# A change to a kernel

A Trainium2 kernel in Tile for eight cores. Each change is traced through the code before it is run; then its result is given, and at the end why.

## The inputs

From the reference program:

~~~python
kernel_name = 'mk_decoder_postln_d1_seqx_r4_370b8a'
~~~

The reference program's inputs, by name, type and shape, before any split over the cores:

~~~text
x: bfloat16 [2, 512, 1024]
ctx_4096: bfloat16 [2, 1024, 1024]
L0_attn_w_q: bfloat16 [1024, 4096]
L0_attn_w_k: bfloat16 [1024, 1024]
L0_attn_w_v: bfloat16 [1024, 1024]
L0_attn_w_o: bfloat16 [4096, 1024]
L0_attn_w_lq: bfloat16 [1024, 256]
L0_attn_w_lk: bfloat16 [256, 4096]
L0_attn_w_lv: bfloat16 [1024, 4096]
L0_attn_w_lo: bfloat16 [4096, 1024]
L0_xattn_x1_scale: bfloat16 [1]
L0_xattn_x1_zp: bfloat16 [1]
L0_xattn_x2_scale: bfloat16 [1]
L0_xattn_x2_zp: bfloat16 [1]
L0_ffn_weight: bfloat16 [1024, 1024]
~~~

## The kernel

This version passes the check below.

~~~python
import numpy as np
import ml_dtypes
import concourse.bass as bass
import concourse.tile as tile
from concourse import mybir
from concourse.libnrt import PhysicalAddress, get_dma_mask_from_physical, logical_to_physical_core_id
BF = mybir.dt.bfloat16
F32 = mybir.dt.float32
ALU = mybir.AluOpType
ACTF = mybir.ActivationFunctionType
AX = mybir.AxisListType
MAGIC = 12582912.0
GROUPS = [list(range(8))]
ALL = ("core_a", "core_b", "hbm")
def input_shard_spec():
    return {
        "ctx_4096": ("core_a", None, None),
        "L0_attn_w_q": (None, ALL),
        "L0_attn_w_k": (None, ALL),
        "L0_attn_w_v": (None, ALL),
        "L0_attn_w_o": (ALL, None),
        "L0_attn_w_lk": (None, ALL),
        "L0_attn_w_lv": (None, ALL),
        "L0_attn_w_lo": (ALL, None),
    }
def _constants():
    bf = ml_dtypes.bfloat16
    ident = np.eye(128, dtype=np.float32)
    i = np.arange(128)
    mask = np.zeros((128, 512), np.float32)
    mask[:, 384:] = np.where(i[None, :] > i[:, None], -1e30, 0.0)
    sel = np.zeros((128, 8, 128), np.float32)
    for r in range(8):
        for p in range(16):
            for tu in range(8):
                sel[r * 16 + p, tu, tu * 16 + p] = 1.0
    inv = 1.0 / 10000.0 ** (np.arange(0, 128, 2, dtype=np.float32) / 128.0)
    fr = np.outer(np.arange(512, dtype=np.float32), inv)
    emb = np.concatenate([fr, fr], -1).T
    cos = np.cos(emb)
    sin = np.sin(emb)
    sin[:64] *= -1.0
    sc = 1.0 / np.sqrt(128.0)
    sin = np.roll(sin, 64, 0)
    rope = np.stack([cos * sc, sin * sc, cos, sin], 1)
    cst = np.concatenate(
        [ident, mask, sel.reshape(128, 1024), rope.reshape(128, 2048)], 1
    )
    return cst.astype(np.float32).astype(bf)
def kernel(tc: tile.TileContext, ins: dict, outs: list) -> None:
    nc = tc.nc
    out = outs[0]
    x = ins["x"]
    cst_d = nc.inline_tensor(_constants(), name="cst")
    pid = nc.gpsimd.partition_id()
    import contextlib
    with contextlib.ExitStack() as st:
        cp = st.enter_context(tc.tile_pool(name="const", bufs=1))
        wk = st.enter_context(tc.tile_pool(name="work", bufs=2))
        ps = st.enter_context(tc.tile_pool(name="psum", bufs=2, space=bass.MemoryType.PSUM))
        def one(shape, name, dt=BF, tag=None):
            return cp.tile(shape, dt, name=name, tag=tag or name, bufs=1)
        cst = one([128, 640], "cst_sb")
        ident = cst[:, 0:128]
        mask = cst[:, 128:640]
        xs = [one([128, 1024], f"x0_{i}") for i in range(4)]
        warm = one([128, 512], "warm")
        nc.vector.memset(warm[:], 0.0)
        nc.scalar.dma_start(out=cst[:, 0:128], in_=cst_d[:, 0:128])
        for i in range(4):
            eng = nc.scalar if i == 2 else nc.sync
            eng.dma_start(out=xs[i][:], in_=x[0, i * 128 : (i + 1) * 128, :])
        wq = one([128, 8, 512], "wq")
        wqr = ins["L0_attn_w_q"].rearrange("(k p) n -> p k n", p=128)
        nc.scalar.dma_start(out=wq[:, :, 0:256], in_=wqr[:, :, 0:256])
        wkk = one([128, 8, 128], "wkk")
        nc.sync.dma_start(out=wkk[:], in_=ins["L0_attn_w_k"].rearrange("(k p) n -> p k n", p=128))
        xown = one([128, 1024], "xown")
        xv = x.rearrange("b (tu c p) d -> b c tu p d", c=4, p=16)
        nc.gpsimd.dma_start(
            out=xown[:],
            in_=xv[bass.ds(pid // 4, 1), bass.ds(pid % 4, 1), :, :, :].rearrange("b c tu p d -> (b c tu) p d"),
        )
        x1own = one([128, 512], "x1own")
        nc.gpsimd.dma_start(
            out=x1own[:],
            in_=x[1, :, :].rearrange("(i p) (g d) -> i g p d", p=128, g=2)[
                bass.ds(pid // 2, 1), bass.ds(pid % 2, 1), :, :
            ].rearrange("i g p d -> (i g p) d"),
        )
        wown = one([128, 1024], "wown")
        nc.gpsimd.dma_start(
            out=wown[:],
            in_=ins["L0_ffn_weight"].rearrange("(c p) n -> c p n", p=128)[bass.ds(pid, 1), :, :].rearrange(
                "c p n -> (c p) n"
            ),
        )
        nc.gpsimd.dma_start(out=cst[:, 128:640], in_=cst_d[:, 128:640])
        scl_b = one([128, 4], "sclb")
        for i, n in enumerate(["L0_xattn_x1_scale", "L0_xattn_x1_zp", "L0_xattn_x2_scale", "L0_xattn_x2_zp"]):
            nc.gpsimd.dma_start(out=scl_b[:, i : i + 1], in_=ins[n][:].partition_broadcast(128))
        rope = one([128, 4, 512], "rope")
        nc.scalar.dma_start(out=rope[:], in_=cst_d[:, 1664:3712].rearrange("p (a n) -> p a n", a=4))
        wlq = one([128, 8, 256], "wlq")
        nc.sync.dma_start(out=wlq[:], in_=ins["L0_attn_w_lq"].rearrange("(k p) n -> p k n", p=128))
        nc.sync.dma_start(out=wq[:, :, 256:512], in_=wqr[:, :, 256:512])
        wv = one([128, 8, 128], "wv")
        nc.sync.dma_start(out=wv[:], in_=ins["L0_attn_w_v"].rearrange("(k p) n -> p k n", p=128))
        wlv = [one([128, 4, 512], f"wlv{i}") for i in range(2)]
        wlvr = ins["L0_attn_w_lv"].rearrange("(k p) n -> p k n", p=128)
        for i in range(2):
            nc.sync.dma_start(out=wlv[i][:], in_=wlvr[:, 4 * i : 4 * i + 4, :])
        wlk = one([128, 2, 512], "wlk")
        nc.sync.dma_start(out=wlk[:], in_=ins["L0_attn_w_lk"].rearrange("(k p) n -> p k n", p=128))
        lqmine = one([128, 256], "lqmine")
        lqall = one([128, 8, 256], "lqall")
        wmine = one([128, 2], "wmine")
        wall = one([128, 8, 2], "wall")
        xT0 = one([128, 8, 512], "xT0")
        xT1mine = one([128, 4, 128], "xT1mine")
        xT1 = one([128, 4, 2, 4, 128], "xT1")
        qT = [one([128, 4, 512], f"qT{b}") for b in range(2)]
        kT = [one([128, 512], f"kT{b}") for b in range(2)]
        lkT = [one([128, 4, 512], f"lkT{b}") for b in range(2)]
        vv = [one([128, 4, 128], f"v{b}") for b in range(2)]
        lvv = [one([128, 4, 512], f"lv{b}") for b in range(2)]
        aT = [one([128, 8, 2, 2, 64], f"aT{t}") for t in range(4)]
        recv = [[one([128, 1024], f"rc{t}_{u}") for u in range(2)] for t in range(3)]
        pieces = [slice(0, 512), slice(512, 768), slice(768, 1024)]
        width = [512, 256, 256]
        recv3 = [one([128, 2 * w], f"rc3_{i}") for i, w in enumerate(width)]
        coll_scope = contextlib.ExitStack()
        coll = coll_scope.enter_context(
            tc.collective(
                replica_groups=GROUPS,
                shared_outs=[lqall[:], xT1[:], wall[:]] + [r[:] for rt in recv + [recv3] for r in rt],
                sems=12,
            )
        )
        sems = coll.sems
        def transpose_into(dst, src, split=False, hold=None, early=False):
            n = src.shape[-1] // 128
            if early:
                pt = ps.tile([128, 8, 128], BF, name="xp", tag="s", bufs=4)
            else:
                pt = ps.tile([128, 8, 128], BF, name="xp", tag="pp")
            for k in range(n):
                tp = nc.tensor.transpose(pt[:, k, :], src[:, k * 128 : (k + 1) * 128], ident)
                if k == 0 and hold:
                    after(tp, hold)
            d = n // 2 if split else n
            marks["xT"] = nc.vector.tensor_copy(out=dst[:, 0:d, :], in_=pt[:, 0:d, :])
            if split:
                nc.scalar.copy(out=dst[:, d:n, :], in_=pt[:, d:n, :])
        def xr(b, k):
            return xT0[:, k, :] if b == 0 else xT1[:, :, k // 4, k % 4, :]
        def xl(b, k, i):
            return xT0[:, k, i * 128 : (i + 1) * 128] if b == 0 else xT1[:, i, k // 4, k % 4, :]
        def keep_warm(n, lhsT, rhs, key=None):
            scr = ps.tile([128, 512], F32, name="scr", tag="pp")
            for i in range(n):
                mm = nc.tensor.matmul(scr[:], lhsT=lhsT, rhs=rhs, start=True, stop=True)
                if key:
                    after(mm, key)
        def mm_acc(o, pairs, hold=None):
            n = len(pairs)
            for i, (l, r) in enumerate(pairs):
                mm = nc.tensor.matmul(o, lhsT=l, rhs=r, start=i == 0, stop=i == n - 1)
                if i == 0 and hold:
                    after(mm, hold)
                marks["mm"] = mm
        marks = {}
        def after(inst, key):
            tc.add_manual_dep(
                inst.ins,
                marks[key].ins.name,
                mybir.DependencyInfo(mybir.DependencyClass.NoSync, mybir.DependencyReason.DATA),
                reason="spread side work",
            )
        def own_lq():
            xoT = one([128, 8, 128], "xoT")
            transpose_into(xoT[:], xown, hold="mm")
            for m in range(2):
                pp = ps.tile([128, 512], F32, name="pp", tag="pp")
                mm_acc(pp[:, 0:128], [(wlq[:, k, m * 128 : (m + 1) * 128], xoT[:, k, :]) for k in range(8)])
                nc.vector.tensor_copy(out=lqmine[:, m * 128 : (m + 1) * 128], in_=pp[:, 0:128])
            inc = coll.remote_dma_broadcast_einops(
                lqall[:], lqmine[:], remote_sem=sems[0], repeat="R p f -> S p R f"
            )
            marks["lq"] = coll.last_trigger
            coll.wait_inc(sems[0], inc, acquire=[lqall[:]])
        def own_wmax():
            for m in range(2):
                red = nc.vector.tensor_reduce(
                    out=wmine[:, m : m + 1], in_=wown[:, m * 512 : (m + 1) * 512],
                    axis=AX.X, op=ALU.max, apply_absolute_value=True,
                )
                after(red, "rope")
            inc = coll.remote_dma_broadcast_einops(
                wall[:], wmine[:], remote_sem=sems[10], repeat="R p f -> S p R f"
            )
            coll.wait_inc(sems[10], inc, acquire=[wall[:]])
        def rope_out(dst, pp, scaled, b, t1_engine=None):
            raw = wk.tile([128, 512], BF, name="raw", tag="raw", bufs=4)
            t1 = wk.tile([128, 512], BF, name="t1", tag="t1", bufs=3)
            t2 = wk.tile([128, 512], BF, name="t2", tag="t2", bufs=3)
            nc.scalar.copy(out=raw[:], in_=pp)
            c = 0 if scaled else 2
            (t1_engine or nc.gpsimd).tensor_mul(out=t1[:], in0=raw[:], in1=rope[:, c, :])
            if b == 0:
                for o, i in ((slice(0, 64), slice(64, 128)), (slice(64, 128), slice(0, 64))):
                    nc.vector.tensor_mul(out=t2[o, :], in0=raw[i, :], in1=rope[i, c + 1, :])
                sw = t2
            else:
                nc.vector.tensor_mul(out=t2[:], in0=raw[:], in1=rope[:, c + 1, :])
                sw = wk.tile([128, 512], BF, name="sw", tag="sw", bufs=3)
                nc.sync.dma_start(out=sw[0:64, :], in_=t2[64:128, :])
                marks["sw"] = nc.sync.dma_start(out=sw[64:128, :], in_=t2[0:64, :])
            marks["rope"] = nc.vector.tensor_add(out=dst, in0=t1[:], in1=sw[:])
        def transpose_x():
            keep_warm(6, warm[:, 0:128], warm[:])
            for i in range(4):
                transpose_into(xT0[:, :, i * 128 : (i + 1) * 128], xs[i], i == 3, None, True)
        def share_x1():
            transpose_into(xT1mine[:], x1own, hold="mm")
            inc = coll.remote_dma_broadcast_einops(
                xT1[:].rearrange("p i g k f -> p (i g) (k f)"), xT1mine[:].rearrange("p k f -> p (k f)"),
                remote_sem=sems[11], repeat="R p f -> S p R f",
            )
            marks["x1"] = coll.last_trigger
            coll.wait_inc(sems[11], inc, acquire=[xT1[:]])
        def proj_psum(b):
            if b == 0:
                return ps.tile([128, 512], F32, name="s", tag="s", bufs=4)
            return ps.tile([128, 512], F32, name="pp", tag="pp")
        def proj_k(b):
            pp = proj_psum(b)
            mm_acc(pp[:], [(wkk[:, k, :], xr(b, k)) for k in range(8)])
            rope_out(kT[b][:], pp[:], False, b)
        def proj_q(b, h):
            pp = proj_psum(b)
            mm_acc(pp[:], [(wq[:, k, h * 128 : (h + 1) * 128], xr(b, k)) for k in range(8)])
            rope_out(qT[b][:, h, :], pp[:], True, b)
        def proj_v(b):
            pv = ps.tile([128, 4, 128], F32, name="pp", tag="pp")
            for i in range(4):
                mm_acc(pv[:, i, :], [(xl(b, k, i), wv[:, k, :]) for k in range(8)])
            nc.scalar.copy(out=vv[b][:], in_=pv[:])
        def proj_lv(b, i, hold=None):
            pp = ps.tile([128, 512], F32, name="pp", tag="pp")
            mm_acc(pp[:], [(xl(b, k, i), wlv[k // 4][:, k % 4, :]) for k in range(8)], hold)
            nc.scalar.copy(out=lvv[b][:, i, :], in_=pp[:])
        def latent_k(b):
            lqv = lqall[:, 4 * b : 4 * b + 4, 0:256].rearrange("p c (m tu q) -> p m tu c q", m=2, tu=8)
            for h in range(4):
                pp = proj_psum(b)
                mm_acc(pp[:], [(wlk[:, m, h * 128 : (h + 1) * 128], lqv[:, m]) for m in range(2)])
                rope_out(lkT[b][:, h, :], pp[:], False, b, nc.vector if (b, h) == (0, 0) else None)
            marks["lk", b] = marks["mm"]
        def attention(b, t, hold=None):
            n = (t + 1) * 128
            for hp in range(2):
                pv = ps.tile([128, 2, 2, 128], F32, name="pv", tag="pv", bufs=1)
                for hh in range(2):
                    h = hp * 2 + hh
                    s = [ps.tile([128, 512], F32, name="s", tag="s", bufs=4) for y in range(2)]
                    qt = qT[b][:, h, t * 128 : (t + 1) * 128]
                    for y in range(2):
                        kk = kT[b][:, 0:n] if y == 0 else lkT[b][:, h, 0:n]
                        marks["pe", b, t, h] = nc.tensor.matmul(s[y][:, 0:n], lhsT=qt, rhs=kk, start=True, stop=True)
                        if hold:
                            after(marks["pe", b, t, h], hold)
                    nm = wk.tile([128, 2], F32, name="nm", tag="nm", bufs=4)
                    sn = wk.tile([128, 2, 512], F32, name="sn", tag="sn", bufs=3)
                    for y in range(2):
                        nc.vector.tensor_tensor_reduce(
                            out=sn[:, y, 0:n], in0=s[y][:, 0:n], in1=mask[:, 512 - n : 512], scale=-1.0,
                            scalar=3.0e38, op0=ALU.add, op1=ALU.min, accum_out=nm[:, y : y + 1],
                        )
                    p = wk.tile([128, 2, 512], BF, name="p", tag="p", bufs=3)
                    sm = wk.tile([128, 2], F32, name="sm", tag="sm", bufs=4)
                    rs = wk.tile([128, 2], F32, name="rs", tag="rs", bufs=4)
                    for y in range(2):
                        marks["act", b, t, h] = nc.scalar.activation(
                            out=p[:, y, 0:n], in_=sn[:, y, 0:n], func=ACTF.Exp,
                            bias=nm[:, y : y + 1], scale=-1.0, accum_out=sm[:, y : y + 1],
                        )
                    nc.vector.reciprocal(out=rs[:], in_=sm[:])
                    marks["pool"] = nc.gpsimd.tensor_scalar(
                        out=p[:, 0, 0:n], in0=p[:, 0, 0:n], scalar1=rs[:, 0:1], scalar2=0.0, op0=ALU.mult, op1=ALU.add
                    )
                    nc.vector.tensor_scalar(
                        out=p[:, 1, 0:n], in0=p[:, 1, 0:n], scalar1=rs[:, 1:2], scalar2=None, op0=ALU.mult
                    )
                    pt = ps.tile([128, 2, 512], BF, name="tp", tag="pt", bufs=1)
                    for y in range(2):
                        for j in range(t + 1):
                            nc.tensor.transpose(
                                pt[:, y, j * 128 : (j + 1) * 128], p[:, y, j * 128 : (j + 1) * 128], ident
                            )
                    pts = wk.tile([128, 2, 512], BF, name="pts", tag="pts", bufs=3)
                    marks["dve", b, t, h] = nc.vector.tensor_copy(out=pts[:, :, 0:n], in_=pt[:, :, 0:n])
                    for y in range(2):
                        mm_acc(
                            pv[:, y, hh, :],
                            [
                                (
                                    vv[b][:, j, :] if y == 0 else lvv[b][:, j, h * 128 : (h + 1) * 128],
                                    pts[:, y, j * 128 : (j + 1) * 128],
                                )
                                for j in range(t + 1)
                            ],
                        )
                for y in range(2):
                    nc.scalar.copy(
                        out=aT[t][:, 4 * y + 2 * hp : 4 * y + 2 * hp + 2, :, b, :],
                        in_=pv[:, y].rearrange("p h (u q) -> p h u q", u=2),
                    )
        held = []
        def oproj(t, hold={}):
            for u in range(2):
                os_ = wk.tile([128, 1024], BF, name="os", tag="os", bufs=3)
                for nh in range(2):
                    pp = ps.tile([128, 512], F32, name="pp", tag="pp")
                    for k in range(8):
                        mm = nc.tensor.matmul(
                            pp[:], lhsT=aT[t][:, k, u].rearrange("p b q -> p (b q)"),
                            rhs=wo[:, k, nh * 512 : (nh + 1) * 512], start=k == 0, stop=k == 7,
                        )
                        if k == 0 and (u, nh) in hold:
                            held.append((mm, hold[u, nh]))
                    nc.scalar.copy(out=os_[:, nh * 512 : (nh + 1) * 512], in_=pp[:])
                sem = sems[1 + 2 * t + u]
                inc = coll.remote_dma_broadcast_einops(
                    recv[t][u][:], os_[:], remote_sem=sem, rearrange="R (S p) n -> S (R p) n"
                )
                coll.wait_inc(sem, inc, acquire=[recv[t][u][:]])
        def oproj_last():
            for i, w in enumerate(width):
                os_ = wk.tile([128, 1024], BF, name="os", tag="os", bufs=3)
                for u in range(2):
                    pp = ps.tile([128, 512], F32, name="pp", tag="pp")
                    mm_acc(
                        pp[:, 0:w],
                        [(aT[3][:, k, u].rearrange("p b q -> p (b q)"), wo[:, k, pieces[i]]) for k in range(8)],
                    )
                    dst = os_[:, u * w : (u + 1) * w]
                    if u == 1 and i > 1:
                        nc.vector.tensor_copy(out=dst, in_=pp[:, 0:w])
                    else:
                        nc.scalar.copy(out=dst, in_=pp[:, 0:w])
                inc = coll.remote_dma_broadcast_einops(
                    recv3[i][:], os_[:, 0 : 2 * w], remote_sem=sems[7 + i], rearrange="R (S p) n -> S (R p) n"
                )
                coll.wait_inc(sems[7 + i], inc, acquire=[recv3[i][:]])
            return os_
        transpose_x()
        proj_q(0, 0)
        proj_q(0, 1)
        proj_k(0)
        own_lq()
        proj_q(0, 2)
        share_x1()
        proj_q(0, 3)
        wo = one([128, 8, 1024], "wo")
        for i, n in enumerate(["L0_attn_w_o", "L0_attn_w_lo"]):
            wr = ins[n].rearrange("(k p) n -> p k n", p=128)
            for j in range(2):
                ld = nc.gpsimd.dma_start(out=wo[:, 4 * i + 2 * j : 4 * i + 2 * j + 2, :], in_=wr[:, 2 * j : 2 * j + 2, :])
                after(ld, "x1")
        sel = one([128, 8, 128], "sel")
        ld = nc.gpsimd.dma_start(out=sel[:], in_=cst_d[:, 640:1664].rearrange("p (a m) -> p a m", a=8))
        after(ld, "x1")
        proj_v(0)
        latent_k(0)
        proj_lv(0, 0)
        proj_lv(0, 1, ("lk", 0))
        proj_k(1)
        marks["k1"] = marks["mm"]
        attention(0, 0, "k1")
        own_wmax()
        proj_lv(0, 2)
        attention(0, 1)
        latent_k(1)
        proj_q(1, 0)
        proj_q(1, 1)
        attention(0, 2)
        proj_lv(0, 3)
        proj_q(1, 2)
        proj_q(1, 3)
        attention(0, 3)
        proj_v(1)
        proj_lv(1, 0)
        attention(1, 0)
        ctx = [one([128, 4, 1024], "ctx0", tag="xT0"), one([128, 4, 1024], "ctx1", tag="wq")]
        cr = ins["ctx_4096"][0].rearrange("(k p) n -> p k n", p=128)
        for k in range(8):
            marks["ld"] = nc.sync.dma_start(out=ctx[k // 4][:, k % 4, :], in_=cr[:, k, :])
            after(marks["ld"], "sw")
        wfr = ins["L0_ffn_weight"].rearrange("(k p) n -> p k n", p=128)
        wfp = [one([128, 2, 1024], f"wf{i}", tag=tg) for i, tg in enumerate(["lkT0", "lv0", "qT0", "rope"])]
        wfk = [wfp[k // 2][:, k % 2, :] for k in range(8)]
        for k in range(8):
            marks["ld"] = nc.sync.dma_start(out=wfk[k], in_=wfr[:, k, :])
            after(marks["ld"], "sw")
        scl = one([128, 4], "scl", F32, tag="lqmine")
        nc.vector.tensor_copy(out=scl[:], in_=scl_b[:])
        rcs = one([128, 2], "rcs", F32)
        nc.vector.reciprocal(out=rcs[:, 0:1], in_=scl[:, 0:1])
        nc.vector.reciprocal(out=rcs[:, 1:2], in_=scl[:, 2:3])
        s12 = one([128, 1], "s12", F32)
        nc.vector.tensor_mul(out=s12[:], in0=scl[:, 0:1], in1=scl[:, 2:3])
        ncs = one([128, 1], "ncs", F32)
        nc.vector.tensor_scalar(out=ncs[:], in0=rcs[:, 0:1], scalar1=-1.0, scalar2=None, op0=ALU.mult)
        ns12 = one([128, 1], "ns12", F32)
        nc.vector.tensor_scalar(out=ns12[:], in0=s12[:], scalar1=-1.0, scalar2=None, op0=ALU.mult)
        nz2 = one([128, 1], "nz2", F32)
        nc.vector.tensor_scalar(out=nz2[:], in0=scl[:, 3:4], scalar1=-1.0, scalar2=None, op0=ALU.mult)
        rsum = one([128, 8], "rsum", F32)
        def quant_ctx(k, key):
            ck = ctx[k // 4][:, k % 4, :]
            a = wk.tile([128, 1024], F32, name="qa", tag="qa", bufs=2)
            first = nc.scalar.activation(out=a[:], in_=ck, func=ACTF.Relu, scale=rcs[:, 1:2], bias=scl[:, 3:4])
            after(first, key)
            nc.vector.tensor_scalar(out=a[:], in0=a[:], scalar1=255.0, scalar2=MAGIC, op0=ALU.min, op1=ALU.add)
            nc.gpsimd.tensor_scalar(out=a[:], in0=a[:], scalar1=1.0, scalar2=-MAGIC, op0=ALU.mult, op1=ALU.add)
            nc.vector.tensor_scalar(
                out=ck, in0=a[:], scalar1=nz2[:, 0:1], scalar2=0.0, op0=ALU.add, op1=ALU.add,
                accum_out=rsum[:, k : k + 1],
            )
        q2 = ctx
        gath = {
            r: one([128, 1024], f"gath{r}", tag=g)
            for r, g in zip(range(1, 8), ["x0_2", "x0_3", "xoT", "wkk", "wv", "wlk", "wown"])
        }
        wm = one([128, 1], "wm", F32)
        nc.vector.tensor_reduce(out=wm[:], in_=wall[:], axis=AX.XY, op=ALU.max)
        proj_lv(1, 1)
        proj_lv(1, 2)
        identf = one([128, 128], "identf", F32)
        nc.gpsimd.tensor_copy(out=identf[:], in_=ident)
        onesr = one([1, 128], "onesr", F32)
        nc.gpsimd.memset(onesr[:], 1.0)
        pw = ps.tile([128, 512], F32, name="pp", tag="pp")
        nc.tensor.transpose(pw[0:1, 0:128], wm[:], identf[:])
        wm1 = one([1, 1], "wm1", F32)
        nc.vector.tensor_reduce(out=wm1[:], in_=pw[0:1, 0:128], axis=AX.X, op=ALU.max)
        attention(1, 1)
        pw2 = ps.tile([128, 512], F32, name="pp", tag="pp")
        nc.tensor.matmul(pw2[:, 0:1], lhsT=onesr[:], rhs=wm1[:], start=True, stop=True)
        ws = one([128, 2], "ws", F32)
        nc.vector.tensor_scalar(out=ws[:, 1:2], in0=pw2[:, 0:1], scalar1=1e-12, scalar2=1.0 / 448.0, op0=ALU.max, op1=ALU.mult)
        nc.vector.reciprocal(out=ws[:, 0:1], in_=ws[:, 1:2])
        oproj(0)
        for g in gath.values():
            after(nc.gpsimd.memset(g[:], 0.0), "pool")
        yT = [one([128, 4, 128], f"yT{i}", tag=f"x0_{i}") for i in range(2)]
        for i in range(2):
            after(nc.gpsimd.memset(yT[i][:, :, 96:128], 0.0), "pool")
        quant_ctx(0, ("act", 1, 1, 1))
        quant_ctx(1, ("act", 1, 1, 3))
        attention(1, 2)
        quant_ctx(2, ("act", 1, 2, 1))
        quant_ctx(3, ("act", 1, 2, 3))
        oproj(1, {(0, 1): ("pe", 1, 2, 3), (1, 0): ("pe", 1, 3, 0), (1, 1): ("pe", 1, 3, 1)})
        proj_lv(1, 3)
        attention(1, 3)
        for mm, key in held:
            after(mm, key)
        for k in range(4, 8):
            quant_ctx(k, ("act", 1, 3, 3))
        for w in wfp:
            sc_ = nc.vector.tensor_scalar(
                out=w[:], in0=w[:], scalar1=ws[:, 0:1], scalar2=448.0, op0=ALU.mult, op1=ALU.min
            )
            after(sc_, ("dve", 1, 3, 3))
            nc.vector.tensor_scalar(out=w[:], in0=w[:], scalar1=-448.0, scalar2=None, op0=ALU.max)
        rmean = one([128, 2, 8], "rmean", F32)
        rm3 = one([128, 8, 3], "rm3")
        nc.vector.tensor_scalar(out=rmean[:, 0, :], in0=rsum[:], scalar1=1.0 / 1024.0, scalar2=None, op0=ALU.mult)
        for i in range(3):
            nc.vector.tensor_copy(out=rm3[:, :, i], in_=rmean[:, i % 2, :])
            if i < 2:
                nc.vector.tensor_sub(out=rmean[:, 1 - i % 2, :], in0=rmean[:, i % 2, :], in1=rm3[:, :, i])
        oproj(2)
        y = [ps.tile([128, 512], F32, name="s", tag="s", bufs=4)[:, 0:w] for w in width]
        os_last = oproj_last()
        marks["last"] = marks["mm"]
        for half, tag in enumerate(["pv", "pt"]):
            yp = ps.tile([128, 4, 96], F32, name="yp", tag=tag, bufs=1)
            for c in range(4):
                for j in range(6):
                    mm = nc.tensor.matmul(
                        yp[:, c, j * 16 : (j + 1) * 16],
                        lhsT=recv[j // 2][j % 2][:, (4 * half + c) * 128 : (4 * half + c + 1) * 128],
                        rhs=sel[:, 0, 0:16], start=True, stop=True,
                    )
                    after(mm, "last")
            copy = nc.vector.tensor_copy if half else nc.scalar.copy
            copy(out=yT[half][:, :, 0:96], in_=yp[:])
        marks["yp"] = mm
        for i, (dst, cols) in enumerate(zip(y, pieces)):
            after(nc.tensor.matmul(dst, lhsT=ident, rhs=xown[:, cols], start=True, stop=False), "yp")
            for k in range(width[i] // 128):
                c = cols.start // 128 + k
                mm = nc.tensor.matmul(
                    dst[:, k * 128 : (k + 1) * 128], lhsT=yT[c // 4][:, c % 4, :], rhs=ident, start=False, stop=False
                )
                after(mm, ("sel", i - 1) if i else "yp")
            for u in range(2):
                w = width[i]
                marks["sel", i] = nc.tensor.matmul(
                    dst, lhsT=sel[:, 6 + u, :], rhs=recv3[i][:, u * w : (u + 1) * w], start=False, stop=u == 1
                )
        eps = one([128, 1], "eps", F32)
        nc.gpsimd.memset(eps[:], 1e-5)
        def power(out_, var, p):
            func = ACTF.Abs_reciprocal_sqrt if p < 0 else ACTF.Sqrt
            nc.scalar.activation(out=out_, in_=var, func=func, bias=eps[:], scale=1.0)
        def small(name, n=1):
            return one([128, n], name, F32)
        quarter = [slice(q * 256, (q + 1) * 256) for q in range(4)]
        def transposed(dst, src, q, tag, **ops):
            pt = ps.tile([128, 2, 128], BF, name="tp", tag=tag, bufs=2 if tag == "pp" else 1)
            for k in range(2):
                marks["tp"] = nc.tensor.transpose(pt[:, k, :], src[:, k * 128 : (k + 1) * 128], ident)
            nc.vector.tensor_scalar(out=dst, in0=pt[:], **ops)
        def product(lhsT, rhs, order=range(8), mean=None):
            if mean is not None:
                mm_acc(mean, [(lhsT[:, k, :], rm3[:, k, :]) for k in order])
            o = []
            for q in range(4):
                if mean is None or q == 0:
                    t_ = ps.tile([128, 512], F32, name="s", tag="s", bufs=4)
                elif q == 1:
                    t_ = ps.tile([128, 512], F32, name="pp", tag="pp")
                else:
                    t_ = ps.tile([128, 512], F32, name="pq", tag=["pt", "pv"][q - 2], bufs=1)
                o.append(t_[:, 0:256])
                mm_acc(o[q], [(lhsT[:, k, :], rhs[k][:, quarter[q]]) for k in order], "tp" if q else None)
            return o
        last = recv3[2]
        st1 = small("st1", 24)[:].rearrange("p (q s) -> p q s", q=4)
        for i, w in enumerate(width):
            dst = y[i]
            for q in range(w // 256):
                nc.vector.bn_stats(out=st1[:, pieces[i].start // 256 + q, :], in_=dst[:, q * 256 : (q + 1) * 256])
        keep_warm(9, ident, last[:])
        mv1, mv3 = small("mv1", 2), small("mv3", 2)
        nc.vector.bn_aggr(out=mv1[:], in_=st1)
        r1 = small("r1", 7)
        rq = small("rq", 3)
        power(r1[:, 0:1], mv1[:, 1:2], -0.5)
        nc.vector.tensor_mul(out=rq[:, 2:3], in0=mv1[:, 0:1], in1=ncs[:])
        nc.vector.tensor_mul(out=rq[:, 0:1], in0=r1[:, 0:1], in1=rcs[:, 0:1])
        nc.vector.scalar_tensor_tensor(
            out=rq[:, 1:2], in0=rq[:, 2:3], scalar=r1[:, 0:1], in1=scl[:, 1:2], op0=ALU.mult, op1=ALU.add
        )
        yq = [y[0][:, 0:256], y[0][:, 256:512], y[1], y[2]]
        q1T = one([128, 8, 128], "q1T", tag="rc1_0")
        turn = [0, 1, 3, 2]
        qfs = [
            one([128, 256], f"qf{q}", F32, tag=f"rc2_{q // 2}" if q % 2 else "rc1_1" if q == 0 else "rc0_1")
            for q in range(4)
        ]
        for q in turn:
            if q == 3:
                nc.vector.tensor_scalar(
                    out=qfs[q][:], in0=yq[q], scalar1=rq[:, 0:1], scalar2=rq[:, 1:2], op0=ALU.mult, op1=ALU.add
                )
                nc.vector.tensor_scalar(
                    out=qfs[q][:], in0=qfs[q][:], scalar1=0.0, scalar2=None, op0=ALU.max
                )
            else:
                nc.scalar.activation(out=qfs[q][:], in_=yq[q], func=ACTF.Relu, scale=rq[:, 0:1], bias=rq[:, 1:2])
        for i, q in enumerate(turn):
            qb = wk.tile([128, 256], BF, name="qb", tag="qb", bufs=4)
            nc.vector.tensor_scalar(
                out=qb[:], in0=qfs[q][:], scalar1=MAGIC, scalar2=MAGIC, op0=ALU.add, op1=ALU.subtract
            )
            transposed(
                q1T[:, 2 * q : 2 * q + 2, :], qb, q, ["pt", "pv"][i % 2],
                scalar1=255.0, scalar2=scl[:, 1:2], op0=ALU.min, op1=ALU.subtract,
            )
        nc.vector.scalar_tensor_tensor(
            out=r1[:, 1:2], in0=mv1[:, 0:1], scalar=-1.0, in1=r1[:, 0:1], op0=ALU.mult, op1=ALU.mult
        )
        pm = ps.tile([128, 512], F32, name="pp", tag="pp")
        yb = product(q1T, [q2[k // 4][:, k % 4, :] for k in range(8)], [0, 1, 2, 3, 6, 7, 4, 5], pm[:, 0:3])
        keep_warm(7, q1T[:, 7, :], q2[1][:, 3, 0:512], "mm")
        nc.vector.tensor_scalar(
            out=r1[:, 4:7], in0=pm[:, 0:3], scalar1=ns12[:, 0:1], scalar2=r1[:, 1:2],
            op0=ALU.mult, op1=ALU.add, accum_out=r1[:, 3:4],
        )
        x1 = one([128, 1024], "x1f", F32, tag="wlq")
        for q in range(4):
            nc.scalar.activation(
                out=x1[:, quarter[q]], in_=yq[q], func=ACTF.Identity, scale=r1[:, 0:1], bias=r1[:, 3:4]
            )
        y2 = one([128, 1024], "y2", F32, tag="wlv0")
        sq = small("sq", 5)
        junk = one([128, 1024], "junk", tag="x0_0")
        ext = small("ext", 5)
        nc.gpsimd.memset(ext[:, 4:5], 1e-12 * 1e-5**0.5)
        for q in range(4):
            c = quarter[q]
            nc.vector.scalar_tensor_tensor(
                out=y2[:, c], in0=yb[q], scalar=s12[:, 0:1], in1=x1[:, c], op0=ALU.mult, op1=ALU.add
            )
            nc.vector.tensor_reduce(
                out=ext[:, q : q + 1], in_=y2[:, c], axis=AX.X, op=ALU.max, apply_absolute_value=True
            )
            nc.scalar.activation(out=junk[:, c], in_=y2[:, c], func=ACTF.Square, accum_out=sq[:, q : q + 1])
        r2 = small("r2", 6)
        nc.vector.tensor_reduce(out=r2[:, 2:3], in_=ext[:], axis=AX.X, op=ALU.max)
        nc.vector.reciprocal(out=r2[:, 3:4], in_=r2[:, 2:3])
        xqT = one([128, 8, 128], "xqT", tag="rc0_0")
        xqs = []
        for q in range(4):
            xq = wk.tile([128, 256], BF, name="qb", tag="qb", bufs=4)
            src = y2[:, q * 256 : (q + 1) * 256]
            if q % 2 == 0:
                marks["xq_dve"] = nc.vector.tensor_scalar(
                    out=xq[:], in0=src, scalar1=r2[:, 3:4], scalar2=None, op0=ALU.mult
                )
            else:
                marks["xq_act"] = nc.scalar.activation(out=xq[:], in_=src, func=ACTF.Copy, scale=r2[:, 3:4])
            xqs.append(xq)
        for q in range(4):
            transposed(
                xqT[:, 2 * q : 2 * q + 2, :], xqs[q], q, ["pt", "pv", "pp", "pp"][q], scalar1=1.0, scalar2=-1.0, op0=ALU.min, op1=ALU.max
            )
        sqr = nc.vector.tensor_reduce(out=sq[:, 4:5], in_=sq[:, 0:4], axis=AX.X, op=ALU.add)
        after(sqr, "xq_dve")
        sqt = nc.scalar.activation(
            out=r2[:, 1:2], in_=sq[:, 4:5], func=ACTF.Abs_reciprocal_sqrt, bias=eps[:], scale=1.0 / 1024.0
        )
        after(sqt, "xq_act")
        fs = small("fs", 2)
        nc.vector.tensor_mul(out=fs[:, 0:1], in0=r2[:, 1:2], in1=ws[:, 1:2])
        nc.vector.tensor_mul(out=fs[:, 1:2], in0=fs[:, 0:1], in1=r2[:, 2:3])
        x2 = one([128, 1024], "x2f", F32, tag="wlv1")
        for j in range(2):
            c = slice(j * 512, (j + 1) * 512)
            nc.scalar.activation(out=x2[:, c], in_=y2[:, c], func=ACTF.Copy, scale=r2[:, 1:2])
        yc = product(xqT, wfk)
        y3 = one([128, 1024], "y3", F32, tag="lqall")
        st3 = small("st3", 24)[:].rearrange("p (q s) -> p q s", q=4)
        for q in range(4):
            c = quarter[q]
            nc.vector.scalar_tensor_tensor(
                out=y3[:, c], in0=yc[q], scalar=fs[:, 1:2], in1=x2[:, c], op0=ALU.mult, op1=ALU.add
            )
            nc.vector.bn_stats(out=st3[:, q, :], in_=y3[:, c])
        nc.vector.bn_aggr(out=mv3[:], in_=st3)
        r3 = small("r3", 2)
        power(r3[:, 0:1], mv3[:, 1:2], -0.5)
        nc.vector.scalar_tensor_tensor(
            out=r3[:, 1:2], in0=mv3[:, 0:1], scalar=-1.0, in1=r3[:, 0:1], op0=ALU.mult, op1=ALU.mult
        )
        fin = one([128, 1024], "fin", tag="x0_1")
        nc.scalar.activation(
            out=fin[:, 768:1024], in_=y3[:, 768:1024], func=ACTF.Identity, scale=r3[:, 0:1], bias=r3[:, 1:2]
        )
        nc.vector.tensor_scalar(
            out=fin[:, 0:768], in0=y3[:, 0:768], scalar1=mv3[:, 0:1], scalar2=r3[:, 0:1],
            op0=ALU.subtract, op1=ALU.mult,
        )
        coll_scope.close()
        with tc.collective(replica_groups=GROUPS, shared_outs=[g[:] for g in gath.values()], sems=7) as c2:
            for arm in tc.SwitchCoreId([mybir.EngineType.Pool]):
                rank = arm.logical % 8
                chip = [
                    logical_to_physical_core_id(arm.logical - rank + r, arm.node_id_4, trn_type="TRN2")
                    for r in range(8)
                ]
                masks = [get_dma_mask_from_physical(c, chip[0]) for c in chip]
                pa = PhysicalAddress.from_phys(chip[0], node_id=arm.node_id_4)
                if rank > 0:
                    c2.remote_dma(
                        gath[rank][:], fin[:], remote_sem=c2.sems[rank - 1],
                        pid=pa.pnc, routing_id=pa.rid, dma_engine_mask=masks[rank],
                    )
                else:
                    c2.wait_entry_barrier(synchronizes=[g[:] for g in gath.values()])
                    for r in range(1, 8):
                        c2.wait_inc(c2.sems[r - 1], bin(masks[r]).count("1"), acquire=[gath[r][:]])
        ov = out.rearrange("b (tu c p) d -> b c tu p d", c=4, p=16)
        for r in range(8):
            src = fin[:] if r == 0 else gath[r][:]
            eng = nc.scalar if r % 2 else nc.sync
            eng.dma_start(out=ov[r // 4, r % 4], in_=src)
~~~

## The check

Each version is built for the chip and then run in the instruction-level simulator with its race detector on. The run must end, and the outputs must be finite and agree with the reference within bounds. A version can fail by a data race, a semaphore race, a deadlock, NaN or inf, wrong values, a read of memory that it has not written, or a refusal by the build. The simulator fills memory that was never written with NaN and refuses most reads of bytes that still belong to an earlier tile. Tile gives a tile its slot at its first write; tiles of one tag take their slots in the order in which the code first writes them, while other ready work may be reordered; a deadlock over slots is found when the kernel is built.

## Change 1, to the kernel above

~~~diff
--- before.py
+++ after.py
@@ -408,12 +408,13 @@
         rcs = one([128, 2], "rcs", F32)
         nc.vector.reciprocal(out=rcs[:, 0:1], in_=scl[:, 0:1])
         nc.vector.reciprocal(out=rcs[:, 1:2], in_=scl[:, 2:3])
-        s12 = one([128, 1], "s12", F32)
-        nc.vector.tensor_mul(out=s12[:], in0=scl[:, 0:1], in1=scl[:, 2:3])
+        rs12 = one([128, 2], "rs12", F32)
+        nc.vector.tensor_mul(out=rs12[:, 0:1], in0=rcs[:, 0:1], in1=rcs[:, 1:2])
+        nc.vector.tensor_scalar(
+            out=rs12[:, 1:2], in0=rs12[:, 0:1], scalar1=rs12[:, 0:1], scalar2=1e-5, op0=ALU.mult, op1=ALU.mult
+        )
         ncs = one([128, 1], "ncs", F32)
         nc.vector.tensor_scalar(out=ncs[:], in0=rcs[:, 0:1], scalar1=-1.0, scalar2=None, op0=ALU.mult)
-        ns12 = one([128, 1], "ns12", F32)
-        nc.vector.tensor_scalar(out=ns12[:], in0=s12[:], scalar1=-1.0, scalar2=None, op0=ALU.mult)
         nz2 = one([128, 1], "nz2", F32)
         nc.vector.tensor_scalar(out=nz2[:], in0=scl[:, 3:4], scalar1=-1.0, scalar2=None, op0=ALU.mult)
         rsum = one([128, 8], "rsum", F32)
@@ -582,34 +583,45 @@
                 q1T[:, 2 * q : 2 * q + 2, :], qb, q, ["pt", "pv"][i % 2],
                 scalar1=255.0, scalar2=scl[:, 1:2], op0=ALU.min, op1=ALU.subtract,
             )
+        nc.vector.tensor_mul(out=r1[:, 2:3], in0=r1[:, 0:1], in1=rs12[:, 0:1])
         nc.vector.scalar_tensor_tensor(
-            out=r1[:, 1:2], in0=mv1[:, 0:1], scalar=-1.0, in1=r1[:, 0:1], op0=ALU.mult, op1=ALU.mult
+            out=r1[:, 1:2], in0=mv1[:, 0:1], scalar=-1.0, in1=r1[:, 2:3], op0=ALU.mult, op1=ALU.mult
         )
         pm = ps.tile([128, 512], F32, name="pp", tag="pp")
         yb = product(q1T, [q2[k // 4][:, k % 4, :] for k in range(8)], [0, 1, 2, 3, 6, 7, 4, 5], pm[:, 0:3])
         keep_warm(7, q1T[:, 7, :], q2[1][:, 3, 0:512], "mm")
         nc.vector.tensor_scalar(
-            out=r1[:, 4:7], in0=pm[:, 0:3], scalar1=ns12[:, 0:1], scalar2=r1[:, 1:2],
+            out=r1[:, 4:7], in0=pm[:, 0:3], scalar1=-1.0, scalar2=r1[:, 1:2],
             op0=ALU.mult, op1=ALU.add, accum_out=r1[:, 3:4],
         )
         x1 = one([128, 1024], "x1f", F32, tag="wlq")
         for q in range(4):
             nc.scalar.activation(
-                out=x1[:, quarter[q]], in_=yq[q], func=ACTF.Identity, scale=r1[:, 0:1], bias=r1[:, 3:4]
+                out=x1[:, quarter[q]], in_=yq[q], func=ACTF.Identity, scale=r1[:, 2:3], bias=r1[:, 3:4]
             )
         y2 = one([128, 1024], "y2", F32, tag="wlv0")
         sq = small("sq", 5)
         junk = one([128, 1024], "junk", tag="x0_0")
-        ext = small("ext", 5)
-        nc.gpsimd.memset(ext[:, 4:5], 1e-12 * 1e-5**0.5)
+        ext = small("ext", 9)
+        mag = one([128, 1024], "mag", tag="rc0_1")
+        nc.gpsimd.tensor_scalar(
+            out=ext[:, 4:5], in0=rs12[:, 0:1], scalar1=1e-12 * 1e-5**0.5, scalar2=0.0, op0=ALU.mult, op1=ALU.add
+        )
         for q in range(4):
             c = quarter[q]
-            nc.vector.scalar_tensor_tensor(
-                out=y2[:, c], in0=yb[q], scalar=s12[:, 0:1], in1=x1[:, c], op0=ALU.mult, op1=ALU.add
-            )
-            nc.vector.tensor_reduce(
-                out=ext[:, q : q + 1], in_=y2[:, c], axis=AX.X, op=ALU.max, apply_absolute_value=True
-            )
+            nc.vector.tensor_tensor_reduce(
+                out=y2[:, c], in0=yb[q], in1=x1[:, c], scale=1.0, scalar=0.0,
+                op0=ALU.add, op1=ALU.max, accum_out=ext[:, q : q + 1],
+            )
+            if q < 3:
+                nc.gpsimd.tensor_scalar(
+                    out=mag[:, c], in0=y2[:, c], scalar1=-1.0, scalar2=0.0, op0=ALU.mult, op1=ALU.max,
+                    accum_out=ext[:, 5 + q : 6 + q],
+                )
+            else:
+                nc.vector.tensor_reduce(
+                    out=ext[:, 5 + q : 6 + q], in_=y2[:, c], axis=AX.X, op=ALU.max, apply_absolute_value=True
+                )
             nc.scalar.activation(out=junk[:, c], in_=y2[:, c], func=ACTF.Square, accum_out=sq[:, q : q + 1])
         r2 = small("r2", 6)
         nc.vector.tensor_reduce(out=r2[:, 2:3], in_=ext[:], axis=AX.X, op=ALU.max)
@@ -633,7 +645,7 @@
         sqr = nc.vector.tensor_reduce(out=sq[:, 4:5], in_=sq[:, 0:4], axis=AX.X, op=ALU.add)
         after(sqr, "xq_dve")
         sqt = nc.scalar.activation(
-            out=r2[:, 1:2], in_=sq[:, 4:5], func=ACTF.Abs_reciprocal_sqrt, bias=eps[:], scale=1.0 / 1024.0
+            out=r2[:, 1:2], in_=sq[:, 4:5], func=ACTF.Abs_reciprocal_sqrt, bias=rs12[:, 1:2], scale=1.0 / 1024.0
         )
         after(sqt, "xq_act")
         fs = small("fs", 2)
~~~

### Trace

1. The hunks, in the diff's order.
 - Scalar set-up: `s12` and `ns12` go. `rs12` [128,2] F32 arrives: column 0 is `rcs0*rcs1`, column 1 is `rs12_0^2*1e-5`.
 - After the `q1T` loop: `r1[:,2:3]` is written, and `r1[:,1:2]` now multiplies by it.
 - After `product`: the `r1[:,4:7]` instruction takes `scalar1=-1.0` in place of `ns12`.
 - `x1`: scale becomes `r1[:,2:3]`.
 - `ext` grows from 5 to 9 columns. `mag` [128,1024] BF joins tag `rc0_1`. The memset of column 4 becomes a Pool `tensor_scalar`.
 - The `y2` loop: `tensor_tensor_reduce` on Vector writes `y2` and `ext[:,q]`. Pool `tensor_scalar` with `accum_out` handles q = 0, 1, 2, and Vector `tensor_reduce` handles q = 3.
 - `sqt`: bias becomes `rs12[:,1:2]` in place of `eps`.
 - No collective, semaphore index or PSUM tag changes.

2. Do removed names survive? `s12` was read by the old `ns12` line and the old `y2` line. `ns12` was read by the `r1[:,4:7]` line. All three are replaced in the diff. The later lines `fs`, `x2`, `y3` and `r3` use neither name. `eps` is still written by its memset and read by `power`. Closed.

3. Is `rs12` written before its reads? `rcs` columns 0 and 1 come from the two reciprocals just above. `in0=rcs[:, 0:1], in1=rcs[:, 1:2]` writes column 0, and the next instruction reads column 0 as input and pointer scalar and writes column 1. Both run on Vector. The Trainium skill's Vector page warns that the drain does not make a same-engine read-after-write safe. These are tile accesses, however, and Tile tracks RAW pairs and emits the semaphores. All operands are F32 on 128 partitions, starting in the same quadrant. Closed.

4. Is the algebra consistent? Let s = x1_scale*x2_scale, so rs12_0 = 1/s. The old code had y2 = s*yb + r*y + (-mean*r - s*sum(pm)). The new code has y2' = yb + (r/s)*y + (-mean*r/s - sum(pm)). Thus y2' = y2/s. `r1[:,2:3]` = r/s is written before `r1[:,1:2]` uses it, and before `x1` uses it. Column 2 of the seven-column `r1` was unused before.

5. Does the three-column sum count the offset three times? The line is `op0=ALU.mult, op1=ALU.add, accum_out=r1[:, 3:4]` with `scalar2=r1[:, 1:2]`. The old version had the same form with the right result, which requires the offset to enter the accumulated sum once. The reduction is therefore by `op1` with `scalar2` as its start. The edit only replaces the -s pointer by the immediate -1, and the offset is already divided by s. An immediate beside a pointer scalar appears in `transposed`, with `scalar1=255.0` and `scalar2=scl[:, 1:2]`. Closed.

6. Does the normalisation undo the 1/s? `sqt` computes 1/sqrt(sum(y2'^2)/1024 + b). With b = 1e-5/s^2 this is s/sqrt(mean(y2^2)+1e-5). `x2` = y2'*r2_1 is the old value. `r2[:,2:3]` is max|y2|/s, so `fs` column 1, which contains r2_1*r2_2, is unchanged. `xq` = y2'/max' is unchanged. The floor in `ext[:,4:5]` is also multiplied by 1/s. Everything up to rounding matches.

7. Does the split maximum give the absolute maximum? In `attention`, `tensor_tensor_reduce` uses `scale=-1.0, scalar=3.0e38, op1=ALU.min`, so `accum_out` is a running min starting from `scalar`. With `scale=1.0, scalar=0.0` and max, `ext[:,q]` = max(0, max y2'). The Pool instruction gives max(-y2', 0), reduced by max, in column 5+q. Whether 0.0 acts elementwise or as the start, the maximum is the same. Their maximum is max|y2'|. For q = 3 the absolute reduce suffices by itself.

8. Is every column of `ext` written before `axis=AX.X` reads all nine? Columns 0-3 come from the four Vector trips. Column 4 comes from Pool. q = 0 writes 5, q = 1 writes 6, q = 2 writes 7, and q = 3 writes 8. None is left out. The final reduce is on Vector and needs Pool's columns, and Tile orders that across engines.

9. Does `mag` take a live slot? `recv[0][1]` is tagged `rc0_1`. In `qfs`, q = 0 takes `rc1_1`, q = 1 takes `rc2_0`, q = 2 takes `rc0_1` and q = 3 takes `rc2_1`. So the chain is recv, `qfs[2]`, `mag`. The last read of `qfs[2]` is its `qb` instruction, before `transposed` and before `product`. `mag` is first written at trip q = 0, which depends on `yb` and hence on that transpose. No cycle arises. Size: 1024 BF is 2048 bytes, the same as `recv[0][1]`. `mag` is never read. Closed.

10. Are the memories legal? Vector's `tensor_tensor_reduce` takes `yb[q]` from PSUM and `x1` from SBUF: one PSUM tensor, as the Trainium skill's PSUM page requires. Pool reads `y2` and `rs12` and writes `mag` and `ext`, all SBUF; it has no PSUM operand. ScalarE's Square also reads `y2`; these two readers of `y2`, which is in SBUF, do not race. Pool's trip q and Vector's trip q+1 use different slices of `y2` and different `ext` columns.

11. Is `accum_out` on `nc.gpsimd.tensor_scalar` legal? Every other `accum_out` in the kernel is on Vector or ScalarE. `quant_ctx` uses Pool for `tensor_scalar` only without it. The Trainium skill describes accumulator outputs for VectorE and ScalarE and does not say whether GPSIMD has one. A refusal by the build remains possible here, and no printed line settles it. The accumulator is F32 while `mag` is BF, the same shape as `junk` with `sq` on ScalarE, so low precision in the accumulator is not at issue.

12. Could the new magnitudes overflow? y2' is y2/s, and its square is held in F32 sums and a BF `junk`, whose exponent range is that of F32. Only extremely small scales would reach its limit; the scale values are not printed.

13. Weighing: algebra, column coverage, slot chain and operand memories all close. The riskiest new access is Pool's `accum_out=ext[:, 5 + q : 6 + q]`. Its ordering closes through the `ext[:]` reduce on Vector, but its engine legality stays unproven and would show as a build refusal. No failure follows from the printed lines, so a pass is forecast with moderate confidence, H being the main alternative.

Verdict before the run: it passes the check (chance of passing: 58 in 100).

### Result

The version was refused by the build.

~~~text
AssertionError: tensor_scalar on nc.gpsimd: accum_out (TensorScalarCacheReduce) is a Vector-engine-only form (neuron-cc: NCC_IBIR766); use nc.vector.tensor_scalar
~~~

## Trying a fix

Step 11 already found this: the message refuses `accum_out` on `nc.gpsimd`, naming TensorScalarCacheReduce as Vector-only. Only the `mag` line with `accum_out=ext[:, 5 + q : 6 + q]` has that form; its engine must be `nc.vector`. The other Pool `tensor_scalar` lines have no `accum_out`.

~~~diff
--- before.py
+++ after.py
@@ -615,5 +615,5 @@
             )
             if q < 3:
-                nc.gpsimd.tensor_scalar(
+                nc.vector.tensor_scalar(
                     out=mag[:, c], in0=y2[:, c], scalar1=-1.0, scalar2=0.0, op0=ALU.mult, op1=ALU.max,
                     accum_out=ext[:, 5 + q : 6 + q],
~~~

The message itself names `nc.vector.tensor_scalar` as the allowed form, and `quant_ctx` already accumulates that way. Columns 5 to 7 of `ext` keep max(0, max(-y2)), while 0 to 3 hold the positive side. No space or semaphore count changes. The remaining risk is that `op1=ALU.max` with `accum_out` has no printed precedent, or that the rescaled algebra hides a second fault; both look small. Chance of passing: 85 in 100.

The patched version passed the check.

The pass confirms that the build accepts the accumulating form on Vector and that the values stay within bounds; the patched version was not run on a chip. For the check, the patch cures the fault and adds no wait by hand. It gives up the Pool share of the magnitude work for q = 0, 1 and 2. Pool could instead write `mag` without an accumulator, with a Vector reduce after it. The run tested no hunk alone.

## Why change 1 failed

The rule that decides the case comes from the message: an engine that accepts an instruction in its plain form need not accept the accumulating form of it. Before the change, column 4 of `ext` came from a Pool memset, and the four maxima came from Vector's `tensor_reduce`, so nothing in the `y2` loop asked Pool for an accumulator.

On a chip. The build refuses this version, so no program exists and nothing reaches a chip.

The trace in hindsight. Step 11 reached the exact operand and asked whether it is legal. It then left the question open, and step 13 turned an unproven form into "No failure follows from the printed lines". The assumption was that a form no printed line forbids is more likely accepted than refused. The printed code hinted at the opposite: `quant_ctx` sends one `tensor_scalar` to Pool without an accumulator and puts the one with `accum_out=rsum[:, k : k + 1]` on Vector. That placement is a hint, not a proof. Step 10 is right that Pool's operands are all in SBUF, but memory placement alone does not make the form legal. The algebra in steps 4 and 6 and the split maximum in step 7 stay in the patched version, which passed.

To carry over. When a change moves a reduction with `accum_out` to `nc.gpsimd.tensor_scalar`, treat it as refused: per this message the accumulating form of `tensor_scalar` is Vector-only, even where the plain form on Pool is accepted.
